# A change to a kernel

A Trainium2 kernel in raw Bass. Each change is traced through the code before it is run; then its result is given, and at the end why.

## The inputs

From the reference program:

~~~python
kernel_name = 'mk_metaformer_d1_conv_nchw256_r4_a75ec5'
_drawn_inputs = setup_inputs
def setup_inputs(seed: int=0):
    np.random.seed(seed)
    _w = jnp.asarray
    def _rec_inputs():
        import jax
        import jax.numpy as jnp
        _gk = jax.random.key(seed)
        x = 7.22e-05 + 1 * jax.random.normal(jax.random.fold_in(_gk, 1), (8, 64, 16, 16), jnp.float32)
        return x
    x = _rec_inputs()
    def _L0_conv_setup():
        import jax, jax.numpy as jnp
        import numpy as np
        key = jax.random.key(seed)
        ks = jax.random.split(key, 7)
        B, C, H, W = (8, 64, 16, 16)
        Ck, Cv, Co = (32, 32, 64)
        s = lambda fan_in: 1.0 / np.sqrt(fan_in)
        return {'x': jax.random.normal(ks[0], (B, C, H, W), dtype=jnp.float32), 'w_kq': jax.random.normal(ks[1], (Ck, C), dtype=jnp.float32) * s(C), 'b_kq': jax.random.normal(ks[2], (Ck,), dtype=jnp.float32) * s(C), 'w_v': jax.random.normal(ks[3], (Cv, C), dtype=jnp.float32) * s(C), 'b_v': jax.random.normal(ks[4], (Cv,), dtype=jnp.float32) * s(C), 'w_o': jax.random.normal(ks[5], (Co, Cv), dtype=jnp.float32) * s(Cv), 'b_o': jax.random.normal(ks[6], (Co,), dtype=jnp.float32) * s(Cv)}
    _L0_conv_all = _L0_conv_setup()
    _L0_conv_in = {k: v for k, v in _L0_conv_all.items() if k in ('w_kq', 'b_kq', 'w_v', 'b_v', 'w_o', 'b_o')}
    del _L0_conv_all
    def _L0_ffn_setup():
        import jax, jax.numpy as jnp
        import numpy as np
        N_EXPERTS = 8
        TOP_K = 2
        key = jax.random.key(seed)
        ks = jax.random.split(key, 5)
        B, T, C, E, H = (8, 512, 64, 8, 682)
        scale = 1.0 / np.sqrt(C)
        return {'x': jax.random.normal(ks[0], (B, T, C), dtype=jnp.float32), 'router_w': jax.random.normal(ks[1], (E, C), dtype=jnp.float32) * scale, 'w1': jax.random.normal(ks[2], (E, H, C), dtype=jnp.float32) * scale, 'w2': jax.random.normal(ks[3], (E, C, H), dtype=jnp.float32) * (1.0 / np.sqrt(H)), 'w3': jax.random.normal(ks[4], (E, H, C), dtype=jnp.float32) * scale}
    _L0_ffn_all = _L0_ffn_setup()
    _L0_ffn_in = {k: v for k, v in _L0_ffn_all.items() if k in ('router_w', 'w1', 'w2', 'w3')}
    del _L0_ffn_all
    return {'x': x, 'L0_conv_w_kq': _L0_conv_in['w_kq'], 'L0_conv_b_kq': _L0_conv_in['b_kq'], 'L0_conv_w_v': _L0_conv_in['w_v'], 'L0_conv_b_v': _L0_conv_in['b_v'], 'L0_conv_w_o': _L0_conv_in['w_o'], 'L0_conv_b_o': _L0_conv_in['b_o'], 'L0_ffn_router_w': _L0_ffn_in['router_w'], 'L0_ffn_w1': _L0_ffn_in['w1'], 'L0_ffn_w2': _L0_ffn_in['w2'], 'L0_ffn_w3': _L0_ffn_in['w3']}
def setup_inputs(seed=0):
    import zlib
    import numpy as np
    out = dict(_drawn_inputs(seed))
    spreads = {}
    factors = {'L0_conv_b_kq': 4.796}
    for name, (base, spread) in spreads.items():
        noise = np.random.default_rng([zlib.crc32(name.encode()), seed]).standard_normal(out[name].shape)
        drawn = base * np.exp(spread * noise) if base else spread * noise
        out[name] = jnp.asarray(drawn.astype(out[name].dtype))
    for name, factor in factors.items():
        out[name] = (out[name] * factor).astype(out[name].dtype)
    return out
~~~

## The kernel

This version passes the check below. Parts that the changes do not touch are left out, as marked.

~~~python
from contextlib import ExitStack
import concourse.bass as bass
from concourse import mybir
F32 = mybir.dt.float32
F32R = mybir.dt.float32r
ALU = mybir.AluOpType
ACT = mybir.ActivationFunctionType
AX = mybir.AxisListType
B, C, N = 8, 64, 256
CK = 32
E, H = 8, 682
P = 128
TILES = B * N // P
BLK = 512
NBLK = B * N // BLK
TPB = BLK // P
BPB = BLK // N
PAIRS = E // 2
CHUNKS = -(-2 * H // P)
SEAM = H // P
SLOTS = SEAM + 1
PW = CHUNKS * P
STEPS = PAIRS * CHUNKS
LAG = 4
RING = 4
EPS = (1e-6, 1e-5)
ROT = 16
DVE_LO = (6, 11, 16, 22, 27, 33, 38, 43)
def metaformer(nc, x_tok, projections, value_output, b_o, w1_t, w3_t, w2_t, gates_dram, out):
    with ExitStack() as ctx:
        def sb(name, shape, dt=F32):
            return ctx.enter_context(nc.sbuf_tensor(name, shape, dt))
        def sem(name):
            return ctx.enter_context(nc.semaphore(name))
        bank = [ctx.enter_context(nc.psum_tensor(f"bank{i}", [P, BLK], F32)) for i in range(8)]
        ident = sb("ident", [P, P])
        order_val = sb("order_val", [P, E])
        neg_half = sb("neg_half", [P, TILES])
        ones_row = sb("ones_row", [1, P])
        w1_raw = sb("w1_raw", [P, 2, PW])
        w3_raw = sb("w3_raw", [P, 2, PW])
        w2_raw = sb("w2_raw", [P, 2, 2 * SLOTS, C])
        w1_split = sb("w1_split", [P, PAIRS, PW], F32R)
        w3_split = sb("w3_split", [P, PAIRS, PW], F32R)
        w2_split = sb("w2_split", [P, PAIRS * 2 * SLOTS, 2, C], F32R)
        proj = sb("proj", [P, CK + E + 1])
        wk = sb("wk", [P, P // CK, CK], F32R)
        vo = sb("vo", [CK, 3 * C + 1])
        bo = sb("bo", [1, C])
        wu = sb("wu", [P, C], F32R)
        router = sb("router", [P, E], F32R)
# ... lines 52 to 72 left out
        picked = sb("picked", [P, TILES, E])
        t_stage = sb("t_stage", [P, TPB, 2, C])
        gates = sb("gates", [P, TILES * E])
        gatesT = sb("gatesT", [P, P])
        act_sb = sb("act_sb", [P, 2, BLK])
        hid = sb("hid", [P, RING, BLK])
        hid_hi = sb("hid_hi", [P, RING, BLK], F32R)
        hid_lo = sb("hid_lo", [P, RING, BLK], F32R)
        gate_b = sb("gate_b", [P, 2, BLK])
        gated = sb("gated", [P, BLK])
        acc = sb("acc", [P, BLK])
        half = sb("half", [C, BLK])
        x_hi = t_hi[:].rearrange("p (k n) -> p k n", n=BLK)
        x_lo = t_lo[:].rearrange("p (k n) -> p k n", n=BLK)
        probs = act_sb[:].rearrange("p r (i n) -> p r i n", n=N)
        kq_left, kq_right = hid_hi[:, 2:4, :], hid_lo[:, 2:4, :]
        xn = hid[:].rearrange("p r (t h c) -> p (r t) h c", h=2, c=C)
        wv, wo = vo[:, 0:2 * C], vo[:, 2 * C:3 * C]
        bk, bv = proj[:, CK + E:], vo[:, 3 * C:]
        x_loaded = [sem("x_loaded_first"), sem("x_loaded_rest")]
        consts_loaded = sem("consts_loaded")
        raw_loaded = [sem("raw_loaded0"), sem("raw_loaded1")]
        stored = sem("stored")
        consts_made = sem("consts_made")
        ident_zeroed = sem("ident_zeroed")
        dve_step = sem("dve_step")
        dve_consts = sem("dve_consts")
        moments_ready = sem("moments_ready")
        variance_ready = sem("variance_ready")
# ... lines 102 to 123 left out
        shifted, exponents = sem("shifted"), sem("exponents")
        gates_ready = sem("gates_ready")
        w_hi_made, w_lo_made = sem("w_hi_made"), sem("w_lo_made")
        h1_done, h3_done = sem("h1_done"), sem("h3_done")
        silu_done = sem("silu_done")
        hid_done = sem("hid_done")
        hid_hi_made = sem("hid_hi_made")
        hid_lo_pool, hid_lo_dve = sem("hid_lo_pool"), sem("hid_lo_dve")
        hid_used = sem("hid_used")
        gates_turned, gatesT_ready = sem("gates_turned"), sem("gatesT_ready")
        gates_stored = sem("gates_stored")
        gate_loaded = [sem("gate_loaded0"), sem("gate_loaded1")]
        y_gated = sem("y_gated")
        acc_added = sem("acc_added")
        half_moved, half_added = sem("half_moved"), sem("half_added")
        result_ready = sem("result_ready")
        S_BANK, PT_BANK, O_BANK, U_BANK = bank[0:2], bank[2:4], bank[4], bank[5]
        T_BANK, K_BANK = bank[6], bank[7]
        H1_BANK, H3_BANK, Y_BANK = bank[0:2], bank[2:4], bank[4:6]
        CONST_DMAS = 3
        RAW_DMAS = 5
        def tiles(k):
            return slice(TPB * k, TPB * (k + 1))
        def cols(k):
            return slice(BLK * k, BLK * (k + 1))
        def step_no(base, place):
            return base * STEPS + place
        def lo_wait(eng, base, place):
            blk, s = divmod(place, STEPS)
            n_dve = sum(d < s for d in DVE_LO)
            if s in DVE_LO:
                eng.wait_ge(hid_lo_dve, base * len(DVE_LO) + blk * len(DVE_LO) + n_dve + 1)
            else:
                n_pool = STEPS - len(DVE_LO)
                eng.wait_ge(hid_lo_pool, base * n_pool + blk * n_pool + s - n_dve + 1)
        FIRST = [CHUNKS * (e // 2) + SEAM * (e % 2) for e in range(E)]
        LAST = [f + SEAM for f in FIRST]
        ROUTE_AT = 4
        TURN_AT = ROUTE_AT + 5
        TRANSPOSE_T_AT = 15
        GATE_AT = {(l + LAG + 1 + (e == 1)) % STEPS: (e, (l + LAG + 1) // STEPS)
                   for e, l in enumerate(LAST) if e}
        GATE_AT[13] = (0, 0)
        FOLD_AT, RESULT_AT = 11, 12
        TAIL = RESULT_AT + 1
        def run_blocks(eng, tick):
            for place in range(ROT):
                tick(0, place, first=True, tail=False)
            with eng.Fori(0, NBLK - 1) as blk:
                for place in range(ROT, STEPS + ROT):
                    tick(blk, place, first=False, tail=False)
            for place in range(ROT, STEPS + TAIL):
                tick(NBLK - 1, place, first=False, tail=place >= STEPS)
        block = ctx.enter_context(nc.Block())
        @block.sync
        def _(sp):
            own = (tiles(0), slice(TPB, TILES))
            sp.dma_start(x_sb[:, own[0], :], x_tok[:, own[0], :]).then_inc(x_loaded[0], 16)
            sp.dma_start(proj[:], projections).then_inc(consts_loaded, 16)
            sp.dma_start(vo[:], value_output).then_inc(consts_loaded, 16)
            sp.dma_start(bo[:], b_o).then_inc(consts_loaded, 16)
            sp.dma_start(x_sb[:, own[1], :], x_tok[:, own[1], :]).then_inc(x_loaded[1], 16)
            for q in range(PAIRS):
                r = q % 2
                if q >= 2:
                    sp.wait_ge(w_lo_made, 3 * (q - 1))
                for raw, src in ((w1_raw, w1_t), (w3_raw, w3_t)):
                    for rows in (slice(0, C), slice(C, P)):
                        sp.dma_start(raw[rows, r, :], src[:, q, :]).then_inc(raw_loaded[r], 16)
                sp.dma_start(w2_raw[:, r, :, :], w2_t[:, q, :, :]).then_inc(raw_loaded[r], 16)
            sp.wait_ge(gatesT_ready, 1)
            sp.dma_start(gates_dram, gatesT[:]).then_inc(gates_stored, 16)
            sp.wait_ge(gates_stored, 16)
            by_expert = gates_dram.rearrange("(t e) n -> e t n", e=E)
            def load_gate(blk, e):
                sp.dma_start(gate_b[:, e % 2, :].rearrange("p (t n) -> p t n", n=P),
                             by_expert[e, bass.ds(blk * TPB, TPB), :].partition_broadcast(P)
                             ).then_inc(gate_loaded[e % 2], 16)
            for e in range(E):
                if e >= 2:
                    sp.wait_ge(y_gated, e - 1)
                load_gate(0, e)
            with sp.Fori(0, NBLK - 1) as blk:
                for e in range(E):
                    sp.wait_ge(y_gated, (blk + 1) * E + e - 1)
                    load_gate(blk + 1, e)
                    if e == 1:
                        sp.wait_ge(result_ready, blk + 1)
                        sp.dma_start(out[:, bass.ds(blk * BPB, BPB), :],
                                     tT[:, bass.ds(blk * BLK, BLK)].rearrange("c (b n) -> c b n", n=N)
                                     ).then_inc(stored, 16)
            sp.wait_ge(result_ready, NBLK)
            sp.dma_start(out[:, BPB * (NBLK - 1):, :],
                         tT[:, cols(NBLK - 1)].rearrange("c (b n) -> c b n", n=N)).then_inc(stored, 16)
            sp.wait_ge(stored, 16 * NBLK)
        @block.gpsimd
        def _(pool):
            nc.gpsimd.memset(ident[:], 0.0).then_inc(ident_zeroed, 1)
            nc.gpsimd.memset(neg_half[:], -0.5).then_inc(consts_made, 1)
            pool.wait_ge(ident_zeroed, 1)
            nc.gpsimd.affine_select(out=ident[:], in_=ident[:], compare_op=ALU.not_equal, fill=1.0, base=0,
                                    pattern=[[-1, P]], channel_multiplier=1).then_inc(consts_made, 1)
            nc.gpsimd.iota(order_val[:], pattern=[[-1, E]], base=E, channel_multiplier=0,
                           allow_small_or_imprecise_dtypes=True).then_inc(consts_made, 1)
            def inverse_deviation(norm, k):
                pool.wait_ge(moments_ready, NBLK * norm + k + 1)
                nc.gpsimd.tensor_scalar(variance[:, norm, tiles(k)], moments[:, norm, tiles(k), 1], EPS[norm], None,
                                        ALU.add).then_inc(variance_ready, 1)
                pool.wait_ge(variance_ready, NBLK * norm + k + 1)
                nc.gpsimd.tensor_tensor(rstd[:, norm, tiles(k)], variance[:, norm, tiles(k)], neg_half[:, tiles(k)],
                                        ALU.pow).then_inc(rstd_ready, 1)
            def split_low_w1(q):
                pool.wait_ge(raw_loaded[q % 2], 16 * RAW_DMAS * (q // 2 + 1))
                if q >= 1:
                    pool.wait_ge(w_lo_made, 3 * q)
                pool.wait_ge(w_hi_made, 3 * q + 1)
                lo = w1_split[C:P, q, :]
                nc.gpsimd.tensor_tensor(lo, w1_raw[C:P, q % 2, :], lo.bitcast(F32), ALU.subtract).then_inc(w_lo_made, 1)
            def split_low_rest(q, before):
                pool.wait_ge(rstd_ready, before)
                pool.wait_ge(w_hi_made, 3 * q + 2)
                lo = w3_split[C:P, q, :]
                nc.gpsimd.tensor_tensor(lo, w3_raw[C:P, q % 2, :], lo.bitcast(F32), ALU.subtract).then_inc(w_lo_made, 1)
                pool.wait_ge(w_hi_made, 3 * q + 3)
                pool.wait_ge(w_lo_made, 3 * q + 2)
                part = slice(2 * SLOTS * q, 2 * SLOTS * (q + 1))
                nc.gpsimd.tensor_tensor(w2_split[:, part, 1, :], w2_raw[:, q % 2, :, :],
                                        w2_split[:, part, 0, :].bitcast(F32), ALU.subtract).then_inc(w_lo_made, 1)
            inverse_deviation(0, 0)
            inverse_deviation(0, 1)
            pool.wait_ge(bias_copied, 1)
            nc.gpsimd.tensor_tensor(x_bias[:], x_sb[:], bias[:].unsqueeze(1).to_broadcast([P, TILES, C]),
                                    ALU.add).then_inc(bias_added, 1)
            pool.wait_ge(bias_added, 1)
            split_low_w1(0)
            pool.wait_ge(w_lo_made, 1)
            inverse_deviation(0, 2)
            inverse_deviation(0, 3)
            split_low_rest(0, NBLK)
            for q in range(1, PAIRS):
                if q + 1 == PAIRS:
                    pool.wait_ge(w_lo_made, 3 * q)
                    inverse_deviation(1, q - 1)
                    pool.wait_ge(rstd_ready, NBLK + q)
                split_low_w1(q)
                pool.wait_ge(w_lo_made, 3 * q + 1)
                inverse_deviation(1, q if q + 1 == PAIRS else q - 1)
                split_low_rest(q, NBLK + q + (q + 1 == PAIRS))
            def tick(base, place, first, tail):
                s = place % STEPS
                if s in DVE_LO or tail:
                    return
                n = step_no(base, place)
                pool.wait_ge(hid_hi_made, n + 1)
                if not (first and place < RING):
                    pool.wait_ge(hid_used, n - RING + 1)
                nc.gpsimd.tensor_tensor(hid_lo[:, s % RING, :], hid[:, s % RING, :],
                                        hid_hi[:, s % RING, :].bitcast(F32), ALU.subtract).then_inc(hid_lo_pool, 1)
            run_blocks(pool, tick)
        @block.scalar
        def _(act):
            def x_high(k):
                act.wait_ge(xT_done, k + 1)
                nc.scalar.copy(x_hi[:, k, :], T_BANK[:]).then_inc(x_hi_ready, 1)
            def kq_high(k):
                act.wait_ge(kq_done, k + 1)
                if k >= 2:
                    act.wait_ge(sim_done, BPB * (k - 1))
                nc.scalar.activation(kq_left[:, k % 2, :], K_BANK[:], ACT.Identity, bias=bk).then_inc(kq_hi_ready, 1)
            def kq_stack(k):
                act.wait_ge(kq_hi_ready, k + 1)
                for rows in (slice(0, CK), slice(2 * CK, 3 * CK)):
                    nc.scalar.copy(kq_right[rows, k % 2, :], kq_left[0:CK, k % 2, :]).then_inc(kq_stacked[0], 1)
            def u_copy(k):
                act.wait_ge(u_done, k + 1)
                nc.scalar.copy(u_sb[:, tiles(k), 0:C],
                               U_BANK[:, 0:TPB * C].rearrange("p (t c) -> p t c", c=C)).then_inc(u_copied, 1)
            def exponentials(b):
                act.wait_ge(max_ready, b + 1)
                if b >= 2:
                    act.wait_ge(probsT_done, b - 1)
                for i in range(2):
                    nc.scalar.activation(probs[:, b % 2, i, :], S_BANK[b % 2][:, N * i:N * (i + 1)], ACT.Exp,
                                         bias=neg_max[:, b, i:i + 1]).then_inc(probs_ready, 1)
            def probsT_copy(b):
                act.wait_ge(probsT_done, b + 1)
                if b >= 2:
                    act.wait_ge(attn_done, b - 1)
                nc.scalar.copy(probsT[:, b % 2, :, :], PT_BANK[b % 2][:]).then_inc(probsT_copied[1], 1)
            def t_high(k):
                act.wait_ge(tnT_done, k + 1)
                nc.scalar.copy(t_hi[:, cols(k)], T_BANK[:]).then_inc(hi_ready, 1)
            def split_high_w1(q):
                act.wait_ge(raw_loaded[q % 2], 16 * RAW_DMAS * (q // 2 + 1))
                nc.scalar.copy(w1_split[:, q, :], w1_raw[:, q % 2, :]).then_inc(w_hi_made, 1)
            def split_high_rest(q):
                nc.scalar.copy(w3_split[:, q, :], w3_raw[:, q % 2, :]).then_inc(w_hi_made, 1)
                nc.scalar.copy(w2_split[:, 2 * SLOTS * q:2 * SLOTS * (q + 1), 0, :],
                               w2_raw[:, q % 2, :, :]).then_inc(w_hi_made, 1)
            x_high(0)
            act.wait_ge(consts_loaded, 16 * CONST_DMAS)
            kq_high(0)
            u_copy(0)
            kq_stack(0)
            split_high_w1(0)
            exponentials(0)
            exponentials(1)
            x_high(1)
            probsT_copy(1)
            kq_high(1)
            u_copy(1)
            kq_stack(1)
            split_high_rest(0)
            for k in range(NBLK):
                if k >= 1:
                    probsT_copy(BPB * k + 1)
                if k + 1 == NBLK:
                    split_high_rest(k)
                else:
                    exponentials(BPB * (k + 1))
                    exponentials(BPB * (k + 1) + 1)
                if k + 2 < NBLK:
                    x_high(k + 2)
                if k + 2 < NBLK:
                    split_high_w1(k + 1)
                    kq_high(k + 2)
                    u_copy(k + 2)
                    kq_stack(k + 2)
                if k >= 1:
                    t_high(k - 1)
                if k + 2 < NBLK:
                    split_high_rest(k + 1)
                elif k + 2 == NBLK:
                    split_high_w1(k + 1)
            def tick(base, place, first, tail):
                s = place % STEPS
                n = step_no(base, place)
                if not tail:
                    act.wait_ge(h1_done, n + 1)
                    if not (first and place < 2):
                        act.wait_ge(hid_done, n - 1)
                    nc.scalar.activation(act_sb[:, s % 2, :], H1_BANK[s % 2][:], ACT.Silu).then_inc(silu_done, 1)
                if place >= 1 and place <= STEPS or not tail and not (first and place == 0):
                    r = (s - 1) % RING
                    act.wait_ge(hid_done, n)
                    if not (first and place < RING + 1):
                        act.wait_ge(hid_used, n - RING)
                    nc.scalar.copy(hid_hi[:, r, :], hid[:, r, :]).then_inc(hid_hi_made, 1)
                if first and place == ROUTE_AT - 2:
                    t_high(NBLK - 1)
                if first and place == ROUTE_AT:
                    act.wait_ge(shifted, 1)
                    nc.scalar.activation(expo[:], picked[:], ACT.Exp).then_inc(exponents, 1)
                if s == TRANSPOSE_T_AT + 1 and not tail:
                    act.wait_ge(tT_done, base + place // STEPS + 1)
                    nc.scalar.copy(tT[:, bass.ds((base + place // STEPS) * BLK, BLK)],
                                   bank[7][0:C, :]).then_inc(tT_copied, 1)
                if s == FOLD_AT and not first and not (tail and place < STEPS):
                    act.wait_ge(acc_added, (base + place // STEPS) * (E - 1))
                    nc.scalar.copy(half[:], acc[C:P, :]).then_inc(half_moved, 1)
            run_blocks(act, tick)
        @block.vector
        def _(dve):
            steps = [0]
            def chain(ins):
                steps[0] += 1
                ins.then_inc(dve_step, 1)
                dve.wait_ge(dve_step, steps[0])
            def statistics(norm, k, src):
                for t in range(TPB * k, TPB * (k + 1)):
                    ins = nc.vector.bn_stats(parts[:, norm, t, :], src[:, t, :])
                chain(ins)
                for t in range(TPB * k, TPB * (k + 1)):
                    ins = nc.vector.bn_aggr(moments[:, norm, t, :], parts[:, norm, t, :])
                ins.then_inc(moments_ready, 1)
            def normalise(norm, k, src, dst, done):
                dve.wait_ge(rstd_ready, NBLK * norm + k + 1)
                for t in range(TPB):
                    tile = TPB * k + t
                    ins = nc.vector.tensor_scalar(dst[:, t, :, :], src[:, tile:tile + 1, :].to_broadcast([P, 2, C]),
                                                  moments[:, norm, tile, 0:1], rstd[:, norm, tile:tile + 1],
                                                  ALU.subtract, ALU.mult)
                ins.then_inc(done, 1)
            def normalise_x(k):
                normalise(0, k, x_sb, xn[:, tiles(k), :, :], xn_ready)
            def t_statistics(k):
                dve.wait_ge(t_ready, TPB * (k + 1))
                statistics(1, k, t_sb)
            def normalise_t(k):
                if k >= 2:
                    dve.wait_ge(tnT_done, k - 1)
                normalise(1, k, t_sb, tn[:, k % 2, :, :, :], tn_ready)
            def x_low(k):
                dve.wait_ge(x_hi_ready, k + 1)
                nc.vector.tensor_tensor(x_lo[:, k, :], T_BANK[:], x_hi[:, k, :].bitcast(F32),
                                        ALU.subtract).then_inc(x_lo_ready, 1)
# ... lines 420 to 431 left out
            def row_max(b):
                dve.wait_ge(sim_done, b + 1)
                nc.vector.tensor_reduce(neg_max[:, b, :], S_BANK[b % 2][:].rearrange("p (i n) -> p i n", n=N),
                                        AX.X, ALU.max, negate=True).then_inc(max_ready, 1)
            def probsT_copy(b):
                dve.wait_ge(probsT_done, b + 1)
                if b >= 2:
                    dve.wait_ge(attn_done, b - 1)
                nc.vector.tensor_copy(probsT[:, b % 2, :, :], PT_BANK[b % 2][:].rearrange("p (j n) -> p j n", n=N)
                                      ).then_inc(probsT_copied[0], 1)
# ... lines 442 to 453 left out
            def t_low(k):
                dve.wait_ge(hi_ready, k + 1)
                nc.vector.tensor_tensor(t_lo[:, cols(k)], T_BANK[:], t_hi[:, cols(k)].bitcast(F32),
                                        ALU.subtract).then_inc(lo_ready, 1)
            def logits_copy(k):
                dve.wait_ge(logits_done, k + 1)
                nc.vector.tensor_copy(logits[:, tiles(k), :],
                                      K_BANK[:, 0:TPB * E].rearrange("p (t e) -> p t e", e=E)
                                      ).then_inc(logits_copied, 1)
            top, code, total, chosen, share, second = (small[:, i, :] for i in range(6))
            def per_e(v):
                return v.unsqueeze(2).to_broadcast([P, TILES, E])
            def largest(scores, value, mask):
                chain(nc.vector.tensor_tensor(mask, scores, per_e(value), ALU.is_equal))
                chain(nc.vector.tensor_tensor(mask, mask, order_val[:].unsqueeze(1).to_broadcast([P, TILES, E]),
                                              ALU.mult))
                chain(nc.vector.tensor_reduce(code, mask, AX.X, ALU.max))
                chain(nc.vector.tensor_tensor(mask, mask, per_e(code), ALU.is_equal))
# ... lines 472 to 546 left out
            def last_block(place):
# ... lines 548 to 553 left out
                if place == ROUTE_AT - 1:
                    logits_copy(NBLK - 1)
                    dve.wait_ge(logits_copied, NBLK)
                    chain(nc.vector.tensor_reduce(top, logits[:], AX.X, ALU.max))
                    nc.vector.tensor_tensor(picked[:], logits[:], per_e(top), ALU.subtract).then_inc(shifted, 1)
                for part in {ROUTE_AT: (0, 1), ROUTE_AT + 1: (2,), ROUTE_AT + 2: (3, 4),
                             ROUTE_AT + 3: (5,)}.get(place, ()):
                    route(part)
            def tick(base, place, first, tail):
                blk, s = divmod(place, STEPS)
                n = step_no(base, place)
                if not tail:
                    dve.wait_ge(silu_done, n + 1)
                    dve.wait_ge(h3_done, n + 1)
                    if not (first and place < RING):
                        dve.wait_ge(hid_hi_made, n - RING + 1)
                        lo_wait(dve, base, place - RING)
                    nc.vector.tensor_tensor(hid[:, s % RING, :], H3_BANK[s % 2][:], act_sb[:, s % 2, :],
                                            ALU.mult).then_inc(hid_done, 1)
                if first:
                    last_block(place)
                if first and place == TURN_AT + 1:
                    dve.wait_ge(gates_turned, 1)
                    nc.vector.tensor_copy(gatesT[:], bank[6][:, 0:P]).then_inc(gatesT_ready, 1)
                if s == TRANSPOSE_T_AT - 2 and not tail:
                    if not first:
                        dve.wait_ge(tT_done, base + blk)
                    nc.vector.tensor_copy(t_stage[:], t_sb[:, bass.ds((base + blk) * TPB, TPB), :].unsqueeze(2)
                                          .to_broadcast([P, TPB, 2, C])).then_inc(t_staged, 1)
                s2 = (s - 2) % STEPS
                if s2 in DVE_LO and not (first and place < 2) and place - 2 < (STEPS if tail else 2 * STEPS):
                    dve.wait_ge(hid_hi_made, n - 1)
                    if not (first and place - 2 < RING):
                        dve.wait_ge(hid_used, n - 2 - RING + 1)
                    nc.vector.tensor_tensor(hid_lo[:, s2 % RING, :], hid[:, s2 % RING, :],
                                            hid_hi[:, s2 % RING, :].bitcast(F32), ALU.subtract
                                            ).then_inc(hid_lo_dve, 1)
                if s in GATE_AT:
                    e, late = GATE_AT[s]
                    of = blk - late
                    if of >= 0 and not (tail and of > 0):
                        ee = base * E + of * E + e
                        dve.wait_ge(hid_used, step_no(base, of * STEPS + LAST[e]) + 1)
                        dve.wait_ge(gate_loaded[e % 2], 16 * ((base + of) * (E // 2) + e // 2 + 1))
                        if e == 0:
                            if not first:
                                dve.wait_ge(result_ready, base + of)
                            nc.vector.tensor_tensor(acc[:], Y_BANK[e % 2][:], gate_b[:, e % 2, :],
                                                    ALU.mult).then_inc(y_gated, 1)
                        else:
                            if e > 1:
                                dve.wait_ge(acc_added, (base + of) * (E - 1) + e - 1)
                            nc.vector.tensor_tensor(gated[:], Y_BANK[e % 2][:], gate_b[:, e % 2, :],
                                                    ALU.mult).then_inc(y_gated, 1)
                            dve.wait_ge(y_gated, ee + 1)
                            nc.vector.tensor_tensor(acc[:], acc[:], gated[:], ALU.add).then_inc(acc_added, 1)
                if s in (FOLD_AT, RESULT_AT) and not first and not (tail and blk == 0):
                    res = tT[:, bass.ds((base + blk - 1) * BLK, BLK)]
                    if s == FOLD_AT:
                        dve.wait_ge(tT_copied, base + blk)
                        dve.wait_ge(acc_added, (base + blk) * (E - 1))
                        nc.vector.tensor_tensor(res, acc[0:C, :], res, ALU.add).then_inc(half_added, 1)
                    else:
                        dve.wait_ge(half_added, base + blk)
                        dve.wait_ge(half_moved, base + blk)
                        nc.vector.tensor_tensor(res, half[:], res, ALU.add).then_inc(result_ready, 1)
            run_blocks(dve, tick)
        @block.tensor
        def _(pe):
            def transpose_x(k):
                pe.wait_ge(xn_ready, k + 1)
                if k >= 1:
                    pe.wait_ge(x_lo_ready, k)
                for t in range(TPB):
                    ins = nc.tensor.transpose(T_BANK[:, P * t:P * (t + 1)], xn[:, TPB * k + t, :, :], ident[:])
                ins.then_inc(xT_done, 1)
            def key_query(k):
                pe.wait_ge(x_hi_ready, k + 1)
                if k >= 1:
                    pe.wait_ge(kq_lo_ready, k)
                nc.tensor.matmul(K_BANK[:], wk[:], x_hi[:, k, :], start=True, stop=False)
                pe.wait_ge(x_lo_ready, k + 1)
                nc.tensor.matmul(K_BANK[:], wk[:], x_lo[:, k, :], start=False, stop=True).then_inc(kq_done, 1)
            def value_out(k):
                if k >= 1:
                    pe.wait_ge(u_copied, k)
                for t in range(TPB):
                    for part, ends in ((x_hi, (True, False)), (x_lo, (False, True))):
                        ins = nc.tensor.matmul(U_BANK[:, C * t:C * (t + 1)], part[:, k, P * t:P * (t + 1)],
                                               wu[:], start=ends[0], stop=ends[1])
                ins.then_inc(u_done, 1)
            def similarity(b):
                k, i0 = b // BPB, N * (b % BPB)
                pe.wait_ge(kq_stacked[0], 2 * (k + 1))
                pe.wait_ge(kq_stacked[1], 2 * (k + 1))
                if b >= 2:
                    pe.wait_ge(probs_ready, 2 * (b - 1))
                for i in range(2):
                    ins = nc.tensor.matmul(S_BANK[b % 2][:, N * i:N * (i + 1)],
                                           kq_left[:, k % 2, i0 + P * i:i0 + P * (i + 1)],
                                           kq_right[:, k % 2, i0:i0 + N], start=True, stop=True)
                ins.then_inc(sim_done, 1)
            def transpose_probs(b):
                pe.wait_ge(probs_ready, 2 * (b + 1))
                if b >= 2:
                    pe.wait_ge(probsT_copied[b % 2], b // 2)
                for i in range(2):
                    for j in range(2):
                        ins = nc.tensor.transpose(PT_BANK[b % 2][:, N * j + P * i:N * j + P * (i + 1)],
                                                  probs[:, b % 2, i, P * j:P * (j + 1)], ident[:])
                ins.then_inc(probsT_done, 1)
# ... lines 665 to 676 left out
            def transpose_t(k):
                pe.wait_ge(tn_ready, k + 1)
                pe.wait_ge(x_lo_ready, NBLK)
                if k >= 1:
                    pe.wait_ge(lo_ready, k)
                for t in range(TPB):
                    ins = nc.tensor.transpose(T_BANK[:, P * t:P * (t + 1)], tn[:, k % 2, t, :, :], ident[:])
                ins.then_inc(tnT_done, 1)
# ... lines 685 to 697 left out
            pe.wait_ge(dve_consts, 2)
            nc.tensor.matmul(bank[0][:, 0:C], wv, wo, start=True, stop=True).then_inc(wu_done, 1)
            nc.tensor.matmul(bank[1][:, 0:C], bv.to_broadcast([CK, P]), wo, start=True, stop=False)
            nc.tensor.matmul(bank[1][:, 0:C], ones_row[:], bo[:], start=False, stop=True).then_inc(bias_done, 1)
            transpose_x(0)
            pe.wait_ge(dve_consts, 5)
# ... lines 704 to 730 left out
                    transpose_t(k - 1)
            def up(base, place, first):
                blk, s = divmod(place, STEPS)
                n = step_no(base, place)
                q, j = divmod(s, CHUNKS)
                if place < STEPS and j == 0:
                    pe.wait_ge(w_hi_made, 3 * (q + 1))
                    pe.wait_ge(w_lo_made, 3 * (q + 1))
                own = bass.ds((base + blk) * BLK, BLK)
                for split, banks, freed, done in ((w1_split, H1_BANK, silu_done, h1_done),
                                                  (w3_split, H3_BANK, hid_done, h3_done)):
                    w = split[:, q, P * j:P * (j + 1)]
                    if not (first and place < 2):
                        pe.wait_ge(freed, n - 1)
                    nc.tensor.matmul(banks[s % 2][:], w, t_hi[:, own], start=True, stop=False)
                    nc.tensor.matmul(banks[s % 2][:], w, t_lo[:, own], start=False, stop=True).then_inc(done, 1)
            def down(base, place, first):
                blk, s = divmod(place, STEPS)
                q, j = divmod(s, CHUNKS)
                pe.wait_ge(hid_hi_made, step_no(base, place) + 1)
                lo_wait(pe, base, place)
                slots = ([(0, j)] if j <= SEAM else []) + ([(1, j - SEAM)] if j >= SEAM else [])
                for side, slot in slots:
                    if slot == 0 and not (first and q == 0):
                        pe.wait_ge(y_gated, (base + blk) * E + 2 * q + side - 1)
                    w = w2_split[:, 2 * SLOTS * q + SLOTS * side + slot, :, :]
                    nc.tensor.matmul(Y_BANK[side][:], w, hid_hi[:, s % RING, :], start=(slot == 0), stop=False)
                    ins = nc.tensor.matmul(Y_BANK[side][:], w, hid_lo[:, s % RING, :], start=False,
                                           stop=(slot == SEAM))
                ins.then_inc(hid_used, 1)
            def tick(base, place, first, tail):
                blk, s = divmod(place, STEPS)
                if not tail:
                    up(base, place, first)
                if first and place == ROUTE_AT - 3:
                    route(NBLK - 2)
                if first and place == ROUTE_AT - 2:
                    transpose_t(NBLK - 1)
                if first and place == ROUTE_AT - 1:
                    route(NBLK - 1)
                if first and place == TURN_AT:
                    pe.wait_ge(gates_ready, 1)
                    nc.tensor.transpose(bank[6][:, 0:P], gates[:], ident[:]).then_inc(gates_turned, 1)
                if s == TRANSPOSE_T_AT and not tail:
                    pe.wait_ge(t_staged, base + blk + 1)
                    if not first:
                        pe.wait_ge(tT_copied, base + blk)
                    for t in range(TPB):
                        ins = nc.tensor.transpose(bank[7][:, P * t:P * (t + 1)], t_stage[:, t, :, :], ident[:])
                    ins.then_inc(tT_done, 1)
                if place >= LAG and (not tail or place - LAG < STEPS):
                    down(base, place - LAG, first)
            run_blocks(pe, tick)
def kernel(**inputs):
    import numpy as np
    import concourse.bacc as bacc
    from concourse.bass_utils import run_bass_kernel_spmd
    a = {k: np.asarray(v) for k, v in inputs.items()}
    def experts(w):
        w = w.reshape(PAIRS, 2 * H, C).transpose(2, 0, 1)
        return np.concatenate([w, np.zeros((C, PAIRS, PW - 2 * H), w.dtype)], axis=2)
    w2 = np.zeros((PAIRS, 2, SLOTS * P, C), a["L0_ffn_w2"].dtype)
    rows = a["L0_ffn_w2"].transpose(0, 2, 1).reshape(PAIRS, 2, H, C)
    w2[:, 0, 0:H] = rows[:, 0]
    at = H - SEAM * P
    w2[:, 1, at:at + H] = rows[:, 1]
    arrays = {
        "x_tok": a["x"].reshape(B, C, N // P, P).transpose(3, 0, 2, 1).reshape(P, TILES, C),
        "projections": np.concatenate([np.tile(a["L0_conv_w_kq"].T, (2, 1)), np.tile(a["L0_ffn_router_w"].T, (2, 1)),
                                       np.tile(a["L0_conv_b_kq"], P // CK)[:, None]], axis=1),
        "value_output": np.concatenate([a["L0_conv_w_v"], a["L0_conv_w_v"], a["L0_conv_w_o"].T,
                                        a["L0_conv_b_v"][:, None]], axis=1),
        "b_o": a["L0_conv_b_o"][None],
        "w1_t": experts(a["L0_ffn_w1"]),
        "w3_t": experts(a["L0_ffn_w3"]),
        "w2_t": w2.reshape(PAIRS, 2 * SLOTS, P, C).transpose(2, 0, 1, 3),
    }
    arrays = {k: np.ascontiguousarray(v) for k, v in arrays.items()}
    nc = bacc.Bacc("TRN2", target_bir_lowering=False, num_devices=1)
    args = [nc.dram_tensor(k, v.shape, F32, kind="ExternalInput").ap() for k, v in arrays.items()]
    out = nc.dram_tensor("out", (B, C, N), F32, kind="ExternalOutput").ap()
    gates_dram = nc.dram_tensor("gates_dram", (TILES * E, P), F32).ap()
    metaformer(nc, *args, gates_dram, out.rearrange("b c n -> c b n"))
    got = run_bass_kernel_spmd(nc, [arrays], core_ids=[0]).results[0]["out"]
    return got.reshape(B, C, 16, 16)
~~~

## The check

Each version is built for the chip and then run in the instruction-level simulator with its race detector on. The run must end, and the outputs must be finite and agree with the reference within bounds. A version can fail by a data race, a semaphore race, a deadlock, NaN or inf, wrong values, a read of memory that it has not written, or a refusal by the build. The simulator fills memory that was never written with NaN and refuses most reads of bytes that still belong to an earlier tile. The race detector takes semaphore waits and drains, with what follows from them, as order. Queue order serves between TensorE's matmuls and transposes, except in the row-tile case below; on another engine it does not order a compute instruction's write after an earlier compute instruction's read, whatever the distance. It also counts as data races, when nothing orders them, two engines on one PSUM bank and 32-partition quadrant, reads included; two matmuls from different row tiles of one tiling mode into one bank and quadrant; and two Pool instructions in which different Q7 cores both read or both write the same 16 partitions, the cores being counted from each operand's start partition. A wait on an engine's compute instruction covers its earlier compute instructions. Most reads of SBUF or PSUM bytes last written under another tensor's name are refused, padding included.

## Change 1, to the kernel above

~~~diff
--- before.py
+++ after.py
@@ -21,11 +21,10 @@
 SLOTS = SEAM + 1
 PW = CHUNKS * P
 STEPS = PAIRS * CHUNKS
-LAG = 4
-RING = 4
+GROUP = 4
+RING = 2 * GROUP
 EPS = (1e-6, 1e-5)
 ROT = 16
-DVE_LO = (6, 11, 16, 22, 27, 33, 38, 43)
 def metaformer(nc, x_tok, projections, value_output, b_o, w1_t, w3_t, w2_t, gates_dram, out):
     with ExitStack() as ctx:
         def sb(name, shape, dt=F32):
@@ -39,10 +38,9 @@
         ones_row = sb("ones_row", [1, P])
         w1_raw = sb("w1_raw", [P, 2, PW])
         w3_raw = sb("w3_raw", [P, 2, PW])
-        w2_raw = sb("w2_raw", [P, 2, 2 * SLOTS, C])
         w1_split = sb("w1_split", [P, PAIRS, PW], F32R)
         w3_split = sb("w3_split", [P, PAIRS, PW], F32R)
-        w2_split = sb("w2_split", [P, PAIRS * 2 * SLOTS, 2, C], F32R)
+        w2_all = sb("w2_all", [P, PAIRS * 2 * SLOTS, C])
         proj = sb("proj", [P, CK + E + 1])
         wk = sb("wk", [P, P // CK, CK], F32R)
         vo = sb("vo", [CK, 3 * C + 1])
@@ -76,8 +74,8 @@
         gatesT = sb("gatesT", [P, P])
         act_sb = sb("act_sb", [P, 2, BLK])
         hid = sb("hid", [P, RING, BLK])
-        hid_hi = sb("hid_hi", [P, RING, BLK], F32R)
-        hid_lo = sb("hid_lo", [P, RING, BLK], F32R)
+        kq_left = sb("kq_left", [P, 2, BLK], F32R)
+        kq_right = sb("kq_right", [P, 2, BLK], F32R)
         gate_b = sb("gate_b", [P, 2, BLK])
         gated = sb("gated", [P, BLK])
         acc = sb("acc", [P, BLK])
@@ -85,13 +83,13 @@
         x_hi = t_hi[:].rearrange("p (k n) -> p k n", n=BLK)
         x_lo = t_lo[:].rearrange("p (k n) -> p k n", n=BLK)
         probs = act_sb[:].rearrange("p r (i n) -> p r i n", n=N)
-        kq_left, kq_right = hid_hi[:, 2:4, :], hid_lo[:, 2:4, :]
-        xn = hid[:].rearrange("p r (t h c) -> p (r t) h c", h=2, c=C)
+        xn = hid[:, 0:NBLK, :].rearrange("p r (t h c) -> p (r t) h c", h=2, c=C)
         wv, wo = vo[:, 0:2 * C], vo[:, 2 * C:3 * C]
         bk, bv = proj[:, CK + E:], vo[:, 3 * C:]
         x_loaded = [sem("x_loaded_first"), sem("x_loaded_rest")]
         consts_loaded = sem("consts_loaded")
         raw_loaded = [sem("raw_loaded0"), sem("raw_loaded1")]
+        w2_loaded = [sem(f"w2_loaded{q}") for q in range(PAIRS)]
         stored = sem("stored")
         consts_made = sem("consts_made")
         ident_zeroed = sem("ident_zeroed")
@@ -127,8 +125,6 @@
         h1_done, h3_done = sem("h1_done"), sem("h3_done")
         silu_done = sem("silu_done")
         hid_done = sem("hid_done")
-        hid_hi_made = sem("hid_hi_made")
-        hid_lo_pool, hid_lo_dve = sem("hid_lo_pool"), sem("hid_lo_dve")
         hid_used = sem("hid_used")
         gates_turned, gatesT_ready = sem("gates_turned"), sem("gatesT_ready")
         gates_stored = sem("gates_stored")
@@ -141,28 +137,21 @@
         T_BANK, K_BANK = bank[6], bank[7]
         H1_BANK, H3_BANK, Y_BANK = bank[0:2], bank[2:4], bank[4:6]
         CONST_DMAS = 3
-        RAW_DMAS = 5
+        RAW_DMAS = 4
         def tiles(k):
             return slice(TPB * k, TPB * (k + 1))
         def cols(k):
             return slice(BLK * k, BLK * (k + 1))
         def step_no(base, place):
             return base * STEPS + place
-        def lo_wait(eng, base, place):
-            blk, s = divmod(place, STEPS)
-            n_dve = sum(d < s for d in DVE_LO)
-            if s in DVE_LO:
-                eng.wait_ge(hid_lo_dve, base * len(DVE_LO) + blk * len(DVE_LO) + n_dve + 1)
-            else:
-                n_pool = STEPS - len(DVE_LO)
-                eng.wait_ge(hid_lo_pool, base * n_pool + blk * n_pool + s - n_dve + 1)
+        def group_end(chunk):
+            return GROUP * (chunk // GROUP) + 2 * GROUP - 1
         FIRST = [CHUNKS * (e // 2) + SEAM * (e % 2) for e in range(E)]
         LAST = [f + SEAM for f in FIRST]
         ROUTE_AT = 4
         TURN_AT = ROUTE_AT + 5
         TRANSPOSE_T_AT = 15
-        GATE_AT = {(l + LAG + 1 + (e == 1)) % STEPS: (e, (l + LAG + 1) // STEPS)
-                   for e, l in enumerate(LAST) if e}
+        GATE_AT = {(group_end(l) + 1) % STEPS: (e, (group_end(l) + 1) // STEPS) for e, l in enumerate(LAST) if e}
         GATE_AT[13] = (0, 0)
         FOLD_AT, RESULT_AT = 11, 12
         TAIL = RESULT_AT + 1
@@ -186,11 +175,12 @@
             for q in range(PAIRS):
                 r = q % 2
                 if q >= 2:
-                    sp.wait_ge(w_lo_made, 3 * (q - 1))
+                    sp.wait_ge(w_lo_made, 2 * (q - 1))
                 for raw, src in ((w1_raw, w1_t), (w3_raw, w3_t)):
                     for rows in (slice(0, C), slice(C, P)):
                         sp.dma_start(raw[rows, r, :], src[:, q, :]).then_inc(raw_loaded[r], 16)
-                sp.dma_start(w2_raw[:, r, :, :], w2_t[:, q, :, :]).then_inc(raw_loaded[r], 16)
+                sp.dma_start(w2_all[:, 2 * SLOTS * q:2 * SLOTS * (q + 1), :], w2_t[:, q, :, :]
+                             ).then_inc(w2_loaded[q], 16)
             sp.wait_ge(gatesT_ready, 1)
             sp.dma_start(gates_dram, gatesT[:]).then_inc(gates_stored, 16)
             sp.wait_ge(gates_stored, 16)
@@ -235,20 +225,15 @@
             def split_low_w1(q):
                 pool.wait_ge(raw_loaded[q % 2], 16 * RAW_DMAS * (q // 2 + 1))
                 if q >= 1:
-                    pool.wait_ge(w_lo_made, 3 * q)
-                pool.wait_ge(w_hi_made, 3 * q + 1)
+                    pool.wait_ge(w_lo_made, 2 * q)
+                pool.wait_ge(w_hi_made, 2 * q + 1)
                 lo = w1_split[C:P, q, :]
                 nc.gpsimd.tensor_tensor(lo, w1_raw[C:P, q % 2, :], lo.bitcast(F32), ALU.subtract).then_inc(w_lo_made, 1)
-            def split_low_rest(q, before):
+            def split_low_w3(q, before):
                 pool.wait_ge(rstd_ready, before)
-                pool.wait_ge(w_hi_made, 3 * q + 2)
+                pool.wait_ge(w_hi_made, 2 * q + 2)
                 lo = w3_split[C:P, q, :]
                 nc.gpsimd.tensor_tensor(lo, w3_raw[C:P, q % 2, :], lo.bitcast(F32), ALU.subtract).then_inc(w_lo_made, 1)
-                pool.wait_ge(w_hi_made, 3 * q + 3)
-                pool.wait_ge(w_lo_made, 3 * q + 2)
-                part = slice(2 * SLOTS * q, 2 * SLOTS * (q + 1))
-                nc.gpsimd.tensor_tensor(w2_split[:, part, 1, :], w2_raw[:, q % 2, :, :],
-                                        w2_split[:, part, 0, :].bitcast(F32), ALU.subtract).then_inc(w_lo_made, 1)
             inverse_deviation(0, 0)
             inverse_deviation(0, 1)
             pool.wait_ge(bias_copied, 1)
@@ -259,27 +244,16 @@
             pool.wait_ge(w_lo_made, 1)
             inverse_deviation(0, 2)
             inverse_deviation(0, 3)
-            split_low_rest(0, NBLK)
+            split_low_w3(0, NBLK)
             for q in range(1, PAIRS):
                 if q + 1 == PAIRS:
-                    pool.wait_ge(w_lo_made, 3 * q)
+                    pool.wait_ge(w_lo_made, 2 * q)
                     inverse_deviation(1, q - 1)
                     pool.wait_ge(rstd_ready, NBLK + q)
                 split_low_w1(q)
-                pool.wait_ge(w_lo_made, 3 * q + 1)
+                pool.wait_ge(w_lo_made, 2 * q + 1)
                 inverse_deviation(1, q if q + 1 == PAIRS else q - 1)
-                split_low_rest(q, NBLK + q + (q + 1 == PAIRS))
-            def tick(base, place, first, tail):
-                s = place % STEPS
-                if s in DVE_LO or tail:
-                    return
-                n = step_no(base, place)
-                pool.wait_ge(hid_hi_made, n + 1)
-                if not (first and place < RING):
-                    pool.wait_ge(hid_used, n - RING + 1)
-                nc.gpsimd.tensor_tensor(hid_lo[:, s % RING, :], hid[:, s % RING, :],
-                                        hid_hi[:, s % RING, :].bitcast(F32), ALU.subtract).then_inc(hid_lo_pool, 1)
-            run_blocks(pool, tick)
+                split_low_w3(q, NBLK + q + (q + 1 == PAIRS))
         @block.scalar
         def _(act):
             def x_high(k):
@@ -316,10 +290,8 @@
             def split_high_w1(q):
                 act.wait_ge(raw_loaded[q % 2], 16 * RAW_DMAS * (q // 2 + 1))
                 nc.scalar.copy(w1_split[:, q, :], w1_raw[:, q % 2, :]).then_inc(w_hi_made, 1)
-            def split_high_rest(q):
+            def split_high_w3(q):
                 nc.scalar.copy(w3_split[:, q, :], w3_raw[:, q % 2, :]).then_inc(w_hi_made, 1)
-                nc.scalar.copy(w2_split[:, 2 * SLOTS * q:2 * SLOTS * (q + 1), 0, :],
-                               w2_raw[:, q % 2, :, :]).then_inc(w_hi_made, 1)
             x_high(0)
             act.wait_ge(consts_loaded, 16 * CONST_DMAS)
             kq_high(0)
@@ -333,12 +305,12 @@
             kq_high(1)
             u_copy(1)
             kq_stack(1)
-            split_high_rest(0)
+            split_high_w3(0)
             for k in range(NBLK):
                 if k >= 1:
                     probsT_copy(BPB * k + 1)
                 if k + 1 == NBLK:
-                    split_high_rest(k)
+                    split_high_w3(k)
                 else:
                     exponentials(BPB * (k + 1))
                     exponentials(BPB * (k + 1) + 1)
@@ -352,7 +324,7 @@
                 if k >= 1:
                     t_high(k - 1)
                 if k + 2 < NBLK:
-                    split_high_rest(k + 1)
+                    split_high_w3(k + 1)
                 elif k + 2 == NBLK:
                     split_high_w1(k + 1)
             def tick(base, place, first, tail):
@@ -363,12 +335,6 @@
                     if not (first and place < 2):
                         act.wait_ge(hid_done, n - 1)
                     nc.scalar.activation(act_sb[:, s % 2, :], H1_BANK[s % 2][:], ACT.Silu).then_inc(silu_done, 1)
-                if place >= 1 and place <= STEPS or not tail and not (first and place == 0):
-                    r = (s - 1) % RING
-                    act.wait_ge(hid_done, n)
-                    if not (first and place < RING + 1):
-                        act.wait_ge(hid_used, n - RING)
-                    nc.scalar.copy(hid_hi[:, r, :], hid[:, r, :]).then_inc(hid_hi_made, 1)
                 if first and place == ROUTE_AT - 2:
                     t_high(NBLK - 1)
                 if first and place == ROUTE_AT:
@@ -566,8 +532,7 @@
                     dve.wait_ge(silu_done, n + 1)
                     dve.wait_ge(h3_done, n + 1)
                     if not (first and place < RING):
-                        dve.wait_ge(hid_hi_made, n - RING + 1)
-                        lo_wait(dve, base, place - RING)
+                        dve.wait_ge(hid_used, n - RING + 1)
                     nc.vector.tensor_tensor(hid[:, s % RING, :], H3_BANK[s % 2][:], act_sb[:, s % 2, :],
                                             ALU.mult).then_inc(hid_done, 1)
                 if first:
@@ -580,14 +545,6 @@
                         dve.wait_ge(tT_done, base + blk)
                     nc.vector.tensor_copy(t_stage[:], t_sb[:, bass.ds((base + blk) * TPB, TPB), :].unsqueeze(2)
                                           .to_broadcast([P, TPB, 2, C])).then_inc(t_staged, 1)
-                s2 = (s - 2) % STEPS
-                if s2 in DVE_LO and not (first and place < 2) and place - 2 < (STEPS if tail else 2 * STEPS):
-                    dve.wait_ge(hid_hi_made, n - 1)
-                    if not (first and place - 2 < RING):
-                        dve.wait_ge(hid_used, n - 2 - RING + 1)
-                    nc.vector.tensor_tensor(hid_lo[:, s2 % RING, :], hid[:, s2 % RING, :],
-                                            hid_hi[:, s2 % RING, :].bitcast(F32), ALU.subtract
-                                            ).then_inc(hid_lo_dve, 1)
                 if s in GATE_AT:
                     e, late = GATE_AT[s]
                     of = blk - late
@@ -734,8 +691,8 @@
                 n = step_no(base, place)
                 q, j = divmod(s, CHUNKS)
                 if place < STEPS and j == 0:
-                    pe.wait_ge(w_hi_made, 3 * (q + 1))
-                    pe.wait_ge(w_lo_made, 3 * (q + 1))
+                    pe.wait_ge(w_hi_made, 2 * (q + 1))
+                    pe.wait_ge(w_lo_made, 2 * (q + 1))
                 own = bass.ds((base + blk) * BLK, BLK)
                 for split, banks, freed, done in ((w1_split, H1_BANK, silu_done, h1_done),
                                                   (w3_split, H3_BANK, hid_done, h3_done)):
@@ -747,16 +704,16 @@
             def down(base, place, first):
                 blk, s = divmod(place, STEPS)
                 q, j = divmod(s, CHUNKS)
-                pe.wait_ge(hid_hi_made, step_no(base, place) + 1)
-                lo_wait(pe, base, place)
+                pe.wait_ge(hid_done, step_no(base, place) + 1)
+                if place < STEPS and j == 0:
+                    pe.wait_ge(w2_loaded[q], 16)
                 slots = ([(0, j)] if j <= SEAM else []) + ([(1, j - SEAM)] if j >= SEAM else [])
                 for side, slot in slots:
                     if slot == 0 and not (first and q == 0):
                         pe.wait_ge(y_gated, (base + blk) * E + 2 * q + side - 1)
-                    w = w2_split[:, 2 * SLOTS * q + SLOTS * side + slot, :, :]
-                    nc.tensor.matmul(Y_BANK[side][:], w, hid_hi[:, s % RING, :], start=(slot == 0), stop=False)
-                    ins = nc.tensor.matmul(Y_BANK[side][:], w, hid_lo[:, s % RING, :], start=False,
-                                           stop=(slot == SEAM))
+                    rows = slice(C * (slot % 2), C * (slot % 2 + 1))
+                    ins = nc.tensor.matmul(Y_BANK[side][rows, :], w2_all[:, 2 * SLOTS * q + SLOTS * side + slot, :],
+                                           hid[:, s % RING, :], start=(slot < 2), stop=(slot >= SEAM - 1))
                 ins.then_inc(hid_used, 1)
             def tick(base, place, first, tail):
                 blk, s = divmod(place, STEPS)
@@ -778,8 +735,10 @@
                     for t in range(TPB):
                         ins = nc.tensor.transpose(bank[7][:, P * t:P * (t + 1)], t_stage[:, t, :, :], ident[:])
                     ins.then_inc(tT_done, 1)
-                if place >= LAG and (not tail or place - LAG < STEPS):
-                    down(base, place - LAG, first)
+                if place % GROUP == GROUP - 1 and place >= RING - 1:
+                    for chunk in range(place - RING + 1, place - GROUP + 1):
+                        if not tail or chunk < STEPS:
+                            down(base, chunk, first)
             run_blocks(pe, tick)
 def kernel(**inputs):
     import numpy as np
~~~

### Trace

1. Hunks in order.
 - Constants: `LAG` and `DVE_LO` go; `GROUP = 4`, `RING = 2 * GROUP` = 8.
 - Buffers: `w2_raw` and `w2_split` are replaced by `w2_all` (F32). `hid_hi` and `hid_lo` go, `hid` grows to 8 slots, `kq_left`/`kq_right` become tensors of their own, and `xn` views `hid` slots 0..3.
 - Semaphores: `w2_loaded[q]` is new; `hid_hi_made`, `hid_lo_pool` and `hid_lo_dve` go.
 - `RAW_DMAS` = 4; `lo_wait` goes; `group_end` feeds `GATE_AT`.
 - sync: w2 DMAs write `w2_all`, and raw-reuse waits use 2 per pair.
 - gpsimd: w2 low split and the per-step tick go; counts are 2 per pair.
 - scalar: w2 high split and the `hid_hi` copy go.
 - vector: the `hid` write now waits on `hid_used`; the low split goes.
 - tensor: `up` waits on 2 per pair; `down` reads `hid` and `w2_all` in fp32 into 64-row halves of Y banks, in groups of four.

2. Constants. `CHUNKS` = ceil(1364/128) = 11, `STEPS` = 44, `SEAM` = 5, `SLOTS` = 6. SBUF per partition: w2_raw −6144, w2_split −24576, w2_all +12288, hid +8192, hid_hi/lo −16384, kq +8192, total −18432 bytes. Space shrinks.

3. Weight counts. Per pair, ACT increments `w_hi_made` twice (w1, w3) and Pool increments `w_lo_made` twice. The order on ACT is w1(0), w3(0), w1(1), w3(1), w1(2), w3(2), w1(3), w3(3), the last at k = 3. Pool's `2 * q + 1` and `2 * q + 2` match it. For raw slot 0 at q = 2, SP waits `w_lo_made` >= 2. Pool's second subtract waited for `w_hi_made` >= 2, so both engines' reads of pair 0 are finished. At q = 3 the wait is 4, likewise sufficient. `raw_loaded` expects 64 per pair from four DMAs of 16. Closed.

4. New w2 operand. Each of the four `w2_all` parts has a single DMA and its own semaphore. `down` executes `pe.wait_ge(w2_loaded[q], 16)` at j = 0 of each pair while place < 44. In the Fori the same static places repeat harmlessly. Every byte is written before its first read. Both matmul operands are F32, K = 128 and M = 64.

5. Are the half-bank outputs legal, and do they accumulate properly? Even slots write rows 0:64, odd slots rows 64:128. Slots 0 and 1 carry `start`; 4 and 5 carry `stop`. The Trainium skill's PSUM page states that `first_mm` clears the bank only on the 32-partition quadrants written, so slot 1's start leaves slot 0's rows alone. All matmuls use the full row span, so these are column tiles, not different row tiles. The gating reads all 128 rows and the final fold adds `acc[C:P]` to `acc[0:C]`, which sums even and odd slots. Correct in value.

6. GATE_AT. LAST = 5, 10, 16, 21, 27, 32, 38, 43. `group_end`+1 gives e1:16, e2:24, e3:28, e4:32, e5:40, e6:44 (s = 0, late 1), e7:48 (s = 4, late 1); e0 is fixed at 13. No keys collide. Chunk 5 is consumed at place 11, so e0 at 13 can proceed. e2's first chunk, 11, runs at place 15 and needs `y_gated` >= 1, supplied by DVE at 13. e3's chunk 16 at place 23 needs 2, supplied at 16. e4's chunk 22 at 27 needs 3, supplied at 24. e7's chunk 38 at 43 needs 6, supplied at 40. Next-block e0 at place 51 needs 7, from 44; chunk 49 at 55 needs 8, from 48. FOLD is at 55, after e7. No cycle here.

7. Group schedule. PE runs downs at places 7, 11, 15 in the prologue: chunks 0..3, 4..7, 8..11. The first loop place that runs a group is 19, with chunks 12..15; the last is 59, with 52..55. The next trip's place 19 takes its own 12..15, which is absolute 56..59. Coverage is continuous. In the tail, place 47 takes 40..43 and place 51 none.

8. Ring reuse inside a block. DVE writes `hid[:, s % RING, :]` after `dve.wait_ge(hid_used, n - RING + 1)`. At n = 8, slot 0, the wait is 1: chunk 0 consumed. At n = 20, slot 4, the wait is 13: chunk 12 consumed. Both are the slot's previous owner. Good while s rises.

9. Does the same hold at the block seam? The index is s % 8 with s = place mod 44, and 44 % 8 = 4. With the former ring of 4, 44 divided evenly. Now:
 - chunks 36..39 use slots 4..7;
 - chunks 40..43 use slots 0..3;
 - chunks 44..47 have s = 0..3 and use slots 0..3 again.
 The reuse distance at the seam is 4, not 8. At n = 44 the DVE wait is `hid_used` >= 37, covering chunks 0..36 only, while slot 0 holds chunk 40. At n = 46 the wait is 39 and slot 2 holds chunk 42; at n = 47 the wait is 40 and slot 3 holds chunk 43.

10. Does any other wait keep DVE back? Its remaining waits before the write are `silu_done` >= n+1 and `h3_done` >= n+1. PE's program at places 44..47 is up(44), up(45), up(46), up(47), then down(40)..down(43). The downs come only at place 47. Thus `h3_done` reaches 47 at up(46), before any of those downs, and 48 at up(47). For n = 46, DVE may write slot 2 once up(46) has finished. Even at n = 47, `h3_done` 48 comes from up(47), which precedes down(43). Neither write waits for its read.

11. Does PE order its read after the write instead? up(47) waits `hid_done` >= n−1 = 46, which covers writes 0..45. So writes 44 and 45 land before down(40) and down(41) read slots 0 and 1: those two reads are ordered but take the wrong chunk. For down(42), the wait is `hid_done` >= 43; write 46 is the 47th increment and is not covered. `down(42)` reads `hid[:, 2, :]` while DVE's write of n = 46 to the same bytes has no ordering either way. The same holds for down(43) against n = 47. `y_gated` is not waited on by downs 40..43, since their slots are 2..5 of side 1. This occurs on every loop trip.

12. Remaining places. DVE's low split and ACT's high copy are gone, and the `hid_hi_made` waits with them; the only reader of `hid` in the expert loop is now PE, whose release is `hid_used`. `act_sb` reuse still has `hid_done` >= n−1, and 44 is even, so its two slots stay aligned. H1/H3 banks alternate likewise. kq low and attend lines are left out; new kq tensors keep the shapes of the old views.

13. Forecast. The seam between blocks breaks the eight-slot ring. Chunks 40 and 41 are overwritten before use, which would give wrong values at the end. Writes 46 and 47 are unordered with the reads of chunks 42 and 43, and the race detector meets that during the first loop trip, before any output comparison. The expected first failure is a data race on `hid`.

Verdict before the run: it fails with a data race (chance of passing: 3 in 100).

### Result

The version failed with a data race.

~~~text
RaceCondition: Single-core race (core 0)
READ(hid) without proper synchronization with prior op WRITE(hid) which is DVE instruction #246, but this READ is only synchronized with DVE instructions through #245.
Prior Instruction I-1387 : DVE TensorTensor wait:S[hid_used]>=R[DVE_tmp_1310] out=[dt.float32@hid_set+1024:[[4096, 128], [1, 512]]] in=[dt.float32@bank2_set:[[512, 128], [1, 512]], dt.float32@act_sb_set:[[1024, 128], [1, 512]]] op=AluOpType.mult  update:S[hid_done]++1
Current Instruction I-2469 :  PE Matmult wait:S[hid_done]>=R[PE_tmp_2422] out=[dt.float32@bank5_set:[[512, 64], [1, 512]]] in=[dt.float32@hid_set+1024:[[4096, 128], [1, 512]], dt.float32@w2_all_set+2944:[[3072, 128], [1, 64]]] start_tensor_calc=False stop_tensor_calc=True tile_size=(128, 64) tile_position=(0, 0)  update:S[hid_used]++1
~~~

## Trying a fix

Steps 9 to 11 found this. `hid_set+1024` is slot 2; `w2_all_set+2944` is part 46, hence chunk 42; DVE #246 is write n = 46. One repair is a ring dividing `STEPS`: `CHUNKS` = 11 does, and the grouped schedule must keep `2 * GROUP`.

~~~diff
--- before.py
+++ after.py
@@ -23,5 +23,5 @@
 STEPS = PAIRS * CHUNKS
 GROUP = 4
-RING = 2 * GROUP
+RING = CHUNKS
 EPS = (1e-6, 1e-5)
 ROT = 16
@@ -736,6 +736,6 @@
                         ins = nc.tensor.transpose(bank[7][:, P * t:P * (t + 1)], t_stage[:, t, :, :], ident[:])
                     ins.then_inc(tT_done, 1)
-                if place % GROUP == GROUP - 1 and place >= RING - 1:
-                    for chunk in range(place - RING + 1, place - GROUP + 1):
+                if place % GROUP == GROUP - 1 and place >= 2 * GROUP - 1:
+                    for chunk in range(place - 2 * GROUP + 1, place - GROUP + 1):
                         if not tail or chunk < STEPS:
                             down(base, chunk, first)
~~~

With 44 = 4 * 11, every slot's previous owner is chunk n - 11, also across the seam, which is what `hid_used` >= n - 10 counts. Before the downs of place p, chunks through p - 8 are issued, so no cycle forms. Three more slots cost 6144 bytes per partition, within the 18432 saved. The remaining risk is a second fault hidden in later trips or the tail; the gate counts recounted there close, so a pass is likely. Chance of passing: 91 in 100.

The patched version passed the check.

The run confirms the repair in the simulator; the patched version was not run on a chip. The patch cures the fault: with 11 slots the wait on `hid_used` counts the chunk whose slot is rewritten, at the seam as elsewhere. It adds no wait. It gives up 6144 of the 18432 bytes saved per partition. The two hunks were tested only together. No other printed place needs mending.

## Why change 1 failed

The rule is arithmetic on the code: an index that restarts every 44 steps and a wait that counts on agree only where the ring's depth divides 44. The kernel before the change had depth 4, which does, so its waits on `hid_hi_made` and the low-half counts named the slot's last owner at the seam too. A chip would be harmed: the engines run independently, and writes 44 and 45 always land before chunks 40 and 41 are read.

The trace in hindsight. The forecast of the trace was right, and steps 9 to 11 decided it. The recounts of steps 2, 3, 6 and 7 hold: the bytes saved, the weight semaphore counts, the gate places and the group coverage.

The patched version keeps the half-bank accumulation, the `w2_loaded` waits and the gate places, so its pass bears out steps 3 to 7 in the simulator. The wrong values foreseen for chunks 40 and 41 were not run to a comparison. Step 12 leaves the unseen attend and kq lines open and does not rest the verdict on them; the patched version passed with them as they are.

To carry over. When a ring's depth changes and its slot is taken from an index that restarts each block while the wait counts globally, check that the depth divides the block length, or that some wait still counts each slot's last owner at the seam, and work the first writes after the seam against those owners.
